# A change to a kernel

A Trainium2 kernel in raw Bass. Each change is traced through the code before it is run; then its result is given, and at the end why.

## The inputs

From the reference program:

~~~python
kernel_name = 'mk_decoder_preln_d1_seqx_r4_5ef8a4'
~~~

The reference program's inputs, by name, type and shape:

~~~text
x: float32 [16, 256, 512]
ctx_2048: float32 [16, 256, 512]
L0_attn_wq: float32 [512, 512]
L0_attn_wk: float32 [32, 512]
L0_attn_wv: float32 [32, 512]
L0_attn_wo: float32 [512, 512]
L0_attn_k_compress_w: float32 [8, 32]
L0_attn_v_compress_w: float32 [8, 32]
L0_attn_k_decompress_w: float32 [32, 8]
L0_attn_v_decompress_w: float32 [32, 8]
L0_xattn_w: float32 [512]
L0_xattn_u: float32 [512]
L0_ffn_w_gate: float32 [2048, 512]
L0_ffn_w_up: float32 [2048, 512]
L0_ffn_w_down: float32 [512, 2048]
L0_ffn_ln_weight: float32 [2048]
~~~

## The kernel

This version passes the check below. Parts that the changes do not touch are left out, as marked.

~~~python
import numpy as np
import concourse.bass as bass
from concourse import mybir
from concourse.alu_op_type import AluOpType as ALU
fp32 = mybir.dt.float32
bf16 = mybir.dt.bfloat16
ACT = mybir.ActivationFunctionType
AX = mybir.AxisListType
B, S, D = 16, 256, 512
H, HD, MLA = 16, 32, 8
I = 2048
P = 128
NT = S // P
NC = D // P
NI = I // P
BLK = 64
NW = S // BLK - 1
QUAD = P // HD
OUTS = 7 * BLK
# ... lines 20 to 24 left out
class Event:
    def __init__(self, nc, name, per=1, unit=1):
        self.sem, self.per, self.unit = nc.alloc_semaphore(name), per, unit
    def at(self, b, k=None):
        return self.unit * (self.per * b + (self.per if k is None else k + 1))
def build(nc, a, out, k_scratch, v_scratch):
    def sb(name, shape, dt=fp32):
        return nc.alloc_sbuf_tensor(name, shape, dt)
    ident = sb("ident", [P, P])
# ... lines 34 to 36 left out
    ln_eps = sb("ln_eps", [P, 2 * NT])
    rms_eps = sb("rms_eps", [P, 1])
    spare = sb("spare", [P, 1])
    warm = sb("warm", [P, 1])
    sum_eps = sb("sum_eps", [P, 1])
    wq_sb = sb("wq_sb", [P, NC, D])
    wo_sb = sb("wo_sb", [P, NC, D])
    w_up_gate = sb("w_up_gate", [P, 2, NC, I], bf16)
    w_down = sb("w_down", [P, NI, D], bf16)
# ... lines 46 to 49 left out
    grow_tab = sb("grow_tab", [P, NT, D])
# ... lines 51 to 59 left out
    wide = sb("wide", [P, 3, NC * S])
    xT, q_cos, q_sin = [wide[:, k, :].rearrange("p (c s) -> p c s", c=NC) for k in range(3)]
    heads_T = q_cos
    q_swap = xT
    ctx_T = sb("ctx_T", [P, NC, S])
    VALUES, KEYS = slice(0, NW * HD), slice(NW * HD, NW * HD + S)
    kv_b = sb("kv_b", [P, NW * HD + 3 * S])
    v_q = kv_b[:, VALUES].rearrange("p (t e) -> p t e", t=NW)
    cos_q, sin_q = [kv_b[:, NW * HD + n * S:NW * HD + (n + 1) * S] for n in (1, 2)]
    LAST = NW
    v_win = sb("v_win", [P, NW + 1, HD])
    k_win = sb("k_win", [P, S])
    ALL, HI = 0, 1
    one_win = sb("one_win", [P, 2, HD])
    arena = sb("arena", [P, NW * H * P])
    prob = arena[:, :].rearrange("p (k h q) -> p k h q", k=NW, h=H)
    tok = wide[:, 1, :].rearrange("p (t d) -> p t d", t=NT)
    tok_f = wide[:, 2, :].rearrange("p (t d) -> p t d", t=NT)
    both = (0, 1)
    rows = sb("rows", [P, 3, NT, D])
    x_rows = [rows[:, k] for k in range(3)]
    sums = sb("sums", [P, 6 * NC * S])
    GG = sums[:, 0:2 * NC * S].rearrange("p (c n s) -> p c n s", c=NC, n=2)
    state = sums[:, 2 * NC * S:2 * NC * S + 2 * NC * (S + 1)].rearrange("p (c n s) -> p c n s", c=NC, n=2)
    DEN, NUM = 0, 1
    at_soft = 2 * NC * S + 2 * NC * (S + 1)
    soft = sums[:, at_soft:at_soft + NC * OUTS].rearrange("p (c q) -> p c q", c=NC)
    amax = sb("amax", [P, 2, NT])
    q_tok = sb("q_tok", [P, NT, D], bf16)
    qT = sb("qT", [P, NC, S], bf16)
# ... lines 90 to 95 left out
    hid_w = work[:, 0:NT * I].rearrange("p (t n) -> p t n", t=NT)
    hid_q = work[:, NT * I:NT * I + NT * I // 2].bitcast(bf16).rearrange("p (t n) -> p t n", t=NT)
    hid_T = work[:, NT * I + NT * I // 2:].bitcast(bf16).rearrange("p (t c s) -> p t c s", t=NT, c=NI)
# ... lines 99 to 107 stand in the diff
        cursor[0] += n
        return arena[0:rows, at:at + n]
# ... lines 110 to 120 stand in the diff
    mats = [a["wgT"].rearrange("(c p) n -> c p n", p=P), a["wuT"].rearrange("(c p) n -> c p n", p=P),
            a["wdT"].rearrange("(k c p) n -> k p c n", p=P, c=NI // NC)]
    tern_dst = [w_up_gate[:, 0, :, :], w_up_gate[:, 1, :, :],
                w_down[:, :, :].rearrange("p (k c) n -> p k (c n)", k=NC)]
    GATE, UP, DOWN = 0, 1, 2
# ... lines 126 to 132 stand in the diff
        return bank[k][:, :].rearrange("p (c s) -> p c s", c=c)
    sc = {n: wkv_s[:, k, :] for k, n in enumerate(("grow", "decay", "u", "bonus", "shift"))}
    PAIRS = B // 2
    TOK_BANK = (1, 7)
    def event(name, per=1, unit=1):
# ... lines 138 to 145 stand in the diff
    xT_loaded, ctx_loaded = [event(n, unit=16) for n in ("xT_loaded", "ctx_loaded")]
# ... lines 147 to 155 stand in the diff
    key_kv, key_roped, grow_made, grow_kept = [event(n) for n in ("key_kv", "key_roped", "grow_made", "grow_kept")]
    key_grown, key_raw, key_ext = event("key_grown", 2), event("key_raw", 2), event("key_ext", 2)
    w_summed, w_round, w_bound, w_tern = [
# ... lines 159 to 166 left out
    q_turned = [event(f"q_turned{k}", unit=32) for k in both]
# ... lines 168 to 170 left out
        event(n, NC) for n in ("den_made", "num_made", "logged", "inverted", "weighted")]
    normed, wo_made = event("normed", 3 * NC), event("wo_made", NT)
    x1_set, x1_bn, x1_mv, x1_var, x1_rstd, x1_norm = [
        event(n, k) for n, k in (("x1_set", NT), ("x1_bn", NT), ("x1_mv", NT), ("x1_var", 1), ("x1_rstd", 1),
                                 ("x1_norm", NT))]
# ... lines 176 to 178 left out
        event(n, 2) for n in ("den_logged", "den_inverted", "refined", "y_part", "y_set")]
    y_T, x2_set, x2_bn, x2_mv, x2_var, x2_rstd = [
        event(n, k) for n, k in (("y_T", NT), ("x2_set", NT), ("x2_bn", NT), ("x2_mv", NT), ("x2_var", 1),
                                 ("x2_rstd", 1))]
    f_norm, f_peak, f_deq, f_scale, f_square, f_scaled, f_quant = [
        event(n, k) for n, k in (("f_norm", NT), ("f_peak", 3), ("f_deq", 2), ("f_scale", 1), ("f_square", 2),
                                 ("f_scaled", NT), ("f_quant", NT))]
# ... lines 186 to 190 left out
                                      ("h_scaled", 1), ("h_quant", 1))]
    down_made, out_set = event("down_made", NT), event("out_set", NT)
    hid_turned = [[event(f"hid_turned{t}{k}", unit=16) for k in both] for t in range(NT)]
# ... lines 194 to 209 stand in the diff
                sy.dma_start(k_scratch[2 * j + u, :, S:].rearrange("e (n s) -> n e s", n=2),
                             rope_rows[j % 2][0:2 * HD, u, :]).then_inc(trig_stored[j % 2].sem, 16)
        def load_weights(m, k):
            if m:
                sy.wait_ge(w_tern[m - 1].sem, w_tern[m - 1].at(0, k))
            dst = w_chunk(m, k)
            sy.dma_start(dst.rearrange("p (c n) -> p c n", n=D) if m == DOWN else dst, mats[m][k]).then_inc(
# ... lines 217 to 223 stand in the diff
            sy.dma_start(x_rows[b % 3], a["x"][b].rearrange("(t p) d -> p t d", p=P)).then_inc(res_loaded[b % 2].sem, 16)
        def load_queries(b):
            if b:
                sy.wait_ge(rotated.sem, rotated.at(b - 1))
            sy.dma_start(xT, a["xT"][b].rearrange("(c p) s -> p c s", p=P)).then_inc(xT_loaded.sem, 16)
        def load_keys(b):
            if b:
                sy.wait_ge(k_set.sem, k_set.at(b - 1))
                sy.wait_ge(v_set.sem, v_set.at(b - 1))
                sy.wait_ge(roped.sem, roped.at(b - 1))
            pair = b // 2
            sy.wait_ge(kv_stored[pair % 2].sem, kv_stored[pair % 2].at(pair // 2))
            sy.wait_ge(trig_stored[pair % 2].sem, trig_stored[pair % 2].at(pair // 2))
            sy.dma_start(kv_b[:, NW * HD:], k_scratch[b].unsqueeze(0).to_broadcast([QUAD, HD, 3 * S])).then_inc(
                kv_loaded.sem, 16)
            windows = bass.AP(v_scratch.tensor, v_scratch[b].offset, [[HD, P], [BLK * HD, NW], [1, HD]])
            sy.dma_start(v_q, windows).then_inc(kv_loaded.sem, 16)
        def load_values(b):
            if b:
                sy.wait_ge(joined.sem, joined.at(b - 1))
            sy.dma_start(ctx_T[:, :, :], a["ctxT"][b].rearrange("(c p) s -> p c s", p=P)).then_inc(ctx_loaded.sem, 16)
        def turn_queries(b, k):
            sy.wait_ge(roped.sem, roped.at(b, 2 * k + 1))
            sy.wait_ge(q_made.sem, q_made.at(b))
            to, of = [x[:, 2 * k:2 * k + 2, :] for x in (q_swap, q_sin)]
            for n in both:
                sy.dma_start(to[n:P:2], of[1 - n:P:2]).then_inc(q_turned[k].sem, 16)
        def turn_tokens(w):
            sy.wait_ge(f_quant.sem, f_quant.at(w))
            if w:
                sy.wait_ge(up_made.sem, up_made.at(w - 1))
            for t in range(NT):
                sy.dma_start(qT[:, :, t * P:(t + 1) * P], q_tok[:, t, :], transpose=True).then_inc(tok_T.sem, 16)
        def turn_hidden(f, t, k):
            sy.wait_ge(h_quant.sem, h_quant.at(f, t))
            if f:
                sy.wait_ge(down_made.sem, down_made.at(f - 1, t))
            half = slice(k * NI // 2, (k + 1) * NI // 2)
            sy.dma_start(hid_T[:, t, half, :], hid_q[:, t, k * I // 2:(k + 1) * I // 2], transpose=True).then_inc(
                hid_turned[t][k].sem, 16)
        def store(f, t):
            sy.wait_ge(out_set.sem, out_set.at(f, t))
            sy.dma_start(out[f].rearrange("(t p) d -> t p d", p=P)[t], x_rows[f % 3][:, t, :]).then_inc(out_stored[t].sem, 16)
        def next_queries(b):
            if b + 1 < B:
                load_queries(b + 1)
        def next_keys(b):
            if b + 1 < B:
                load_keys(b + 1)
        def next_residual(b):
            if b + 1 < B:
                load_residual(b + 1)
# ... lines 276 to 296 stand in the diff
            do_att, do_wkv, do_ffn = b < B, 0 <= w < B, f >= 0
            if do_att:
# ... lines 299 to 324 left out
                next_residual(b)
        for t in range(NT):
# ... lines 327 to 350 stand in the diff
            if j:
                te.wait_ge(key_raw.sem, key_raw.at(j - 1))
            te.matmul(bank[6][0:HD, :], grown_by[:, 0:HD], roped.rearrange("p u s -> p (u s)"), start=True,
                      stop=True).then_inc(key_grown.sem, 1)
            by = grown_by.rearrange("p (g e) -> p g e", g=2)
            for u in both:
                for t in range(NT):
                    n = u * NT + t
                    at = n * 2 * HD
                    last = te.matmul(bank[TOK_BANK[j % 2]][:, at:at + 2 * HD].rearrange("p (g e) -> p g e", g=2),
                                     roped[:, u, t * P:(t + 1) * P], by, start=n == 0, stop=True,
                                     skip_group_check=True)
            last.then_inc(key_grown.sem, 1)
        def column_means(dst, weights, made):
            for c in range(NC):
                last = te.matmul(dst, ones_mean, weights[:, c, :], start=c == 0, stop=c == NC - 1)
# ... lines 367 to 385 stand in the diff
            te.wait_ge(xT_loaded.sem, xT_loaded.at(b))
            if b == 0:
                te.wait_ge(wq_centred.sem, wq_centred.at(0))
                te.wait_ge(key_raw.sem, key_raw.at(PAIRS - 2))
            if b:
                te.wait_ge(x1_set.sem, x1_set.at(b - 1, k))
            for n in (2 * k, 2 * k + 1):
                for c in range(NC):
                    last = te.matmul(in_bank(k, 2)[:, n % 2, :], wq_sb[:, c, n * P:(n + 1) * P], xT[:, c, :],
                                     start=c == 0, stop=c == NC - 1)
            last.then_inc(q_made.sem, 1)
        def scores(b, c):
            if c == 0:
                if b:
                    te.wait_ge(exp_set.sem, exp_set.at(b - 1))
                else:
                    te.wait_ge(key_rows.sem, key_rows.at(PAIRS - 1))
# ... lines 403 to 407 left out
            for n in range(NW):
                window = slice(n * BLK, n * BLK + P)
                for j in range(QUAD):
                    head = slice(j * HD, (j + 1) * HD)
                    last = te.matmul(bank[j][:, n * P:(n + 1) * P], k_win[head, window], q_cos[head, c, window],
                                     start=True, stop=True, skip_group_check=True)
                    if n == NW - 1:
                        last.then_inc(scored.sem, 1)
        def four_heads(b, c, k, by):
            for n in range(NW):
                for j in range(QUAD):
                    te.matmul(bank[k][j * HD:(j + 1) * HD, n * P:(n + 1) * P], by(n), prob[:, n, QUAD * c + j, :],
                              start=n == 0, stop=True, skip_group_check=True)
            for j in range(QUAD):
                last = te.matmul(bank[k][j * HD:(j + 1) * HD, NW * P:OUTS], by(LAST), prob[:, NW - 1, QUAD * c + j, BLK:],
                                 start=False, stop=True, skip_group_check=True)
            return last
# ... lines 425 to 431 left out
        def attention_out(b, t):
# ... lines 433 to 435 left out
            for c in range(NC):
                last = te.matmul(bank[t][:, :], heads_T[:, c, t * P:(t + 1) * P], wo_sb[:, c, :],
                                 start=c == 0, stop=c == NC - 1)
            last.then_inc(wo_made.sem, 1)
        def wkv_keys(b):
            if b:
                te.wait_ge(x2_set.sem, x2_set.at(b - 1))
            for t in range(NT):
                te.wait_ge(x1_key.sem, x1_key.at(b, t))
                for c in range(NC):
                    last = te.transpose(in_bank(2 + c // 2, 2)[:, c % 2, t * P:(t + 1) * P],
                                        tok[:, t, c * P:(c + 1) * P], ident[:, :])
            last.then_inc(key_T.sem, 1)
        def wkv_back(w, t):
# ... lines 450 to 452 left out
            for c in range(NC):
                last = te.transpose(in_bank(3 - t, NC)[:, c, :], GG[:, c, NUM, t * P:(t + 1) * P], ident[:, :])
            last.then_inc(y_T.sem, 1)
        def gate_up(f, t, n):
            cols = slice(n * FN, (n + 1) * FN)
            for m, made in ((0, gate_made), (1, up_made)):
# ... lines 459 to 470 left out
                for c in range(NC):
                    last = te.matmul(bank[4 + k % 4][:, :], qT[:, c, t * P:(t + 1) * P], w_up_gate[:, m, c, cols],
                                     start=c == 0, stop=c == NC - 1)
                last.then_inc(made.sem, 1)
        def down(f, t, k):
# ... lines 476 to 479 left out
            for c in range(k * NI // 2, (k + 1) * NI // 2):
                last = te.matmul(bank[6 + t][:, :], hid_T[:, t, c, :], w_down[:, c, :],
                                 start=c == 0, stop=c == NI - 1)
            if k:
                last.then_inc(down_made.sem, 1)
        te.wait_ge(const_loads.sem, const_loads.at(0))
        te.wait_ge(win_set.sem, win_set.at(0))
        for i in range(B + 2):
# ... lines 488 to 528 left out
            if do_wkv:
                gate_up(w, 1, 0)
                gate_up(w, 1, 1)
# ... lines 532 to 538 stand in the diff
        def keep_raw(j):
            if j >= 2:
                se.wait_ge(kv_stored[j % 2].sem, kv_stored[j % 2].at(j // 2 - 1))
                se.wait_ge(key_ext.sem, key_ext.at(j - 2))
            se.wait_ge(key_grown.sem, key_grown.at(j, 0))
            se.copy(k_raw[j % 2], in_bank(6, 2)[0:HD]).then_inc(key_raw.sem, 1)
            se.wait_ge(key_raw.sem, key_raw.at(j, 0))
            se.dma_start(k_scratch[2 * j:2 * j + 2, :, 0:S].rearrange("u p n -> p u n"), k_raw[j % 2]).then_inc(
                kv_stored[j % 2].sem, 16)
            se.wait_ge(key_grown.sem, key_grown.at(j, 1))
            grown = bank[TOK_BANK[j % 2]][:, 0:4 * 2 * HD].rearrange("p (n g e) -> p g n e", n=4, g=2)
            se.copy(raw[j % 2], grown).then_inc(key_raw.sem, 1)
            se.wait_ge(key_raw.sem, key_raw.at(j))
            for u in both:
                se.dma_start(v_scratch[2 * j + u].rearrange("(t p) e -> p t e", p=P), v_raw[j % 2][:, u]).then_inc(
                    kv_stored[j % 2].sem, 16)
        def sum_weights(m, k):
            before = (m, k - 1) if k else (m - 1, NC - 1) if m else None
            if before:
                se.wait_ge(w_summed[before[0]].sem, w_summed[before[0]].at(0, before[1]))
            se.wait_ge(w_loaded[m][k].sem, w_loaded[m][k].at(0))
            se.activation(junk[:, :], w_chunk(m, k), ACT.Abs, accum_out=abs_sums[:, m, k:k + 1]).then_inc(
                w_summed[m].sem, 1)
        def wkv_tables():
# ... lines 563 to 572 stand in the diff
                se.wait_ge(grid_set.sem, grid_set.at(0))
            if b:
                se.wait_ge(num_made.sem, num_made.at(b - 1))
            se.activation(v_win[:, 0:NW, :], v_q, ACT.Identity, scale=grid[:, 0, 1:2], bias=grid[:, 2, 1:2]).then_inc(
                v_set.sem, 1)
            se.activation(v_win[BLK:P, LAST, :], v_q[BLK:P, NW - 1, :], ACT.Identity, scale=grid[BLK:P, 0, 1:2],
                          bias=grid[BLK:P, 2, 1:2]).then_inc(v_set.sem, 1)
            if b:
                se.wait_ge(scored.sem, scored.at(b - 1))
            se.activation(k_win[:, :], kv_b[:, KEYS], ACT.Identity, scale=grid[:, 0, 0:1], bias=grid[:, 2, 0:1]).then_inc(
                k_set.sem, 1)
        def probs(b, c):
            for j in range(QUAD):
                if b and c == 0 and j == 0:
                    se.wait_ge(num_made.sem, num_made.at(b - 1))
                elif c == 0 and j == 0:
                    for k in both:
                        se.wait_ge(trig_stored[k].sem, trig_stored[k].at(PAIRS // 2 - 1))
                        se.wait_ge(kv_stored[k].sem, kv_stored[k].at(PAIRS // 2 - 1))
                se.wait_ge(scored.sem, scored.at(b, QUAD * c + j))
                se.activation(prob[:, :, QUAD * c + j, :], bank[j][:, 0:NW * P].rearrange("p (k q) -> p k q", k=NW),
                              ACT.Sigmoid, scale=float(1.0 / np.sqrt(HD))).then_inc(prob_set.sem, 1)
        def logs(b, c):
# ... lines 596 to 598 left out
            se.activation(soft[:, c, :], bank[c][:, 0:OUTS], ACT.Ln, bias=sum_eps[:, :]).then_inc(
                logged.sem, 1)
        def inverses(b, c):
            se.wait_ge(logged.sem, logged.at(b, c))
            se.activation(soft[:, c, :], soft[:, c, :], ACT.Exp, scale=-1.0).then_inc(inverted.sem, 1)
        def wkv_logs(w, k):
            cs = slice(2 * k, 2 * k + 2)
            se.wait_ge(joined.sem, joined.at(w))
            se.activation(state[:, cs, DEN, 1:], GG[:, cs, DEN, :], ACT.Ln).then_inc(den_logged.sem, 1)
        def wkv_inverses(w, k):
            cs = slice(2 * k, 2 * k + 2)
            se.wait_ge(den_logged.sem, den_logged.at(w, k))
            se.activation(state[:, cs, DEN, 1:], state[:, cs, DEN, 1:], ACT.Exp, scale=-1.0).then_inc(
                den_inverted.sem, 1)
        def scale_tokens(w):
            se.wait_ge(f_norm.sem, f_norm.at(w))
            se.wait_ge(f_scale.sem, f_scale.at(w))
            for t in range(NT):
                se.activation(tok_f[:, t, :], tok_f[:, t, :], ACT.Copy, scale=amax[:, 1, t:t + 1]).then_inc(
                    f_scaled.sem, 1)
        def scale_hidden(f, t):
            se.wait_ge(z_set.sem, z_set.at(f, NF * t + NF - 1))
            se.wait_ge(h_scale.sem, h_scale.at(f, 4 * t + 3))
            se.activation(hid_w[:, t, :], hid_w[:, t, :], ACT.Copy, scale=col[t]["qscale"]).then_inc(h_scaled.sem, 1)
        def exps(b):
# ... lines 624 to 626 left out
            for c in range(NC):
                se.activation(GG[:, c, DEN, :], in_bank(2 + c // 2, 2)[:, c % 2, :], ACT.Exp,
                              bias=sc["shift"][:, c:c + 1]).then_inc(exp_set.sem, 1)
        def silu(f, t, n):
# ... lines 631 to 635 left out
            se.activation(gated[:, n % 2, :], bank[4 + 2 * (n % 2)][:, :], ACT.Silu,
                          scale=deq[:, 0, t:t + 1]).then_inc(silu_set.sem, 1)
        def squares(f, t, n):
            se.wait_ge(hid_set.sem, hid_set.at(f, NF * t + n))
            se.activation(gated[:, n % 2, :], hid[:, n % 2, :], ACT.Square,
                          accum_out=fs[:, t, n:n + 1]).then_inc(sq_set.sem, 1)
        for i in range(B + 2):
            b, w, f = i, i - 1, i - 2
# ... lines 644 to 654 stand in the diff
                probs(b, 1)
            if do_att:
# ... lines 657 to 697 left out
            if i == 0:
                sum_weights(UP, 0)
                sum_weights(UP, 1)
                sum_weights(UP, 2)
                sum_weights(UP, 3)
                sum_weights(DOWN, 0)
                sum_weights(DOWN, 1)
                sum_weights(DOWN, 2)
                sum_weights(DOWN, 3)
    def vector_program(ve):
        ve.memset(minus_half[:, :], -0.5).then_inc(eps_set.sem, 1)
        ve.memset(rms_eps[:, :], RMS_EPS).then_inc(eps_set.sem, 1)
# ... lines 710 to 733 stand in the diff
            ve.wait_ge(wq_mean.sem, wq_mean.at(0))
# ... lines 735 to 744 stand in the diff
            ve.wait_ge(key_rows.sem, key_rows.at(j))
            if j >= 2:
                ve.wait_ge(key_grown.sem, key_grown.at(j - 2))
            ve.tensor_tensor(roped_kv[j % 2], in_bank(4 + j % 2, 2)[0:3 * HD], rope_rows[j % 2], op=ALU.mult).then_inc(
                key_roped.sem, 1)
        def keys_ext(j):
            ve.wait_ge(key_raw.sem, key_raw.at(j))
            ve.tensor_reduce(ext[:, :, 0, 4 * j:4 * j + 4], raw[j % 2], AX.X, ALU.max).then_inc(key_ext.sem, 1)
            ve.tensor_reduce(ext[:, :, 1, 4 * j:4 * j + 4], raw[j % 2], AX.X, ALU.min, negate=True).then_inc(
                key_ext.sem, 1)
        def round_weights(m, k):
# ... lines 756 to 763 left out
            ve.tensor_scalar(tern_dst[m][:, k, :], w_chunk(m, k), MAGIC, None, ALU.subtract).then_inc(
                w_tern[m].sem, 1)
        def wkv_constants():
# ... lines 767 to 779 left out
            ve.memset(v_win[:, :, :], 0.0).then_inc(win_set.sem, 1)
        def window_ones():
            ve.memset(one_win[:, :, :], 0.0).then_inc(win_set.sem, 1)
            ve.wait_ge(win_set.sem, win_set.at(0, 0))
            ve.memset(one_win[:, ALL, :], 1.0).then_inc(win_set.sem, 1)
            ve.memset(one_win[BLK:P, HI, :], 1.0).then_inc(win_set.sem, 1)
        def weight_mean(m):
            ve.wait_ge(w_summed[m].sem, w_summed[m].at(0))
            ve.tensor_reduce(abs_sum[:, m:m + 1], abs_sums[:, m, :], AX.X, ALU.add).then_inc(w_col[m].sem, 1)
            ve.wait_ge(w_all[m].sem, w_all[m].at(0))
            ve.tensor_scalar(w_mean[:, m:m + 1], abs_tot[:, m:m + 1], 1.0 / (I * D), QUANT_EPS, ALU.mult,
                             ALU.max).then_inc(w_mean_set[m].sem, 1)
            ve.wait_ge(w_mean_set[m].sem, w_mean_set[m].at(0))
            ve.reciprocal(w_scale[:, m:m + 1], w_mean[:, m:m + 1]).then_inc(w_scale_set[m].sem, 1)
        def set_grid():
            both_ext = ext_all[:, :].rearrange("p (n m) -> p m n", m=2)
            ve.wait_ge(key_ext.sem, key_ext.at(PAIRS - 1))
# ... lines 797 to 802 left out
            ve.tensor_scalar(grid[:, 2, :], both_ext[:, 1, :], -1.0, None, ALU.mult).then_inc(grid_set.sem, 1)
            ve.wait_ge(grid_set.sem, grid_set.at(0, 2))
# ... lines 805 to 821 stand in the diff
            st, mv, rs = stats[name]
            ve.wait_ge(bn.sem, bn.at(b))
            ve.memset(spare[:, :], 0.0)
            for t in range(NT):
                ve.bn_aggr(mv[:, t, :], st[:, t, :]).then_inc(mv_done.sem, 1)
        def normalise(name, src, dst, done):
            st, mv, rs = stats[name]
            for t in range(NT):
                ve.tensor_scalar(dst[:, t, :], src[:, t, :], mv[:, t, 0:1], rs[:, t:t + 1],
                                 ALU.subtract, ALU.mult).then_inc(done.sem, 1)
        def keys_grid(b):
            ve.wait_ge(kv_loaded.sem, kv_loaded.at(b))
            for n, x in ((0, kv_b[:, KEYS]), (1, kv_b[:, VALUES])):
                ve.tensor_scalar(x, x, grid[:, 2, n:n + 1], grid[:, 1, n:n + 1], ALU.subtract, ALU.mult).then_inc(
                    kv_grid.sem, 1)
            ve.wait_ge(kv_grid.sem, kv_grid.at(b, 1))
            both_kv = kv_b[:, 0:NW * HD + S]
            ve.tensor_scalar(both_kv, both_kv, MAGIC, MAGIC + 255.0, ALU.add, ALU.min).then_inc(kv_grid.sem, 1)
            ve.wait_ge(kv_grid.sem, kv_grid.at(b, 2))
            ve.tensor_scalar(both_kv, both_kv, MAGIC, 0.0, ALU.subtract, ALU.max).then_inc(kv_grid.sem, 1)
        def rope(b, k):
# ... lines 843 to 846 left out
            for dst, by in ((q_cos, cos_q), (q_sin, sin_q)):
                ve.tensor_tensor(dst[:, 2 * k:2 * k + 2, :], in_bank(k, 2), by.unsqueeze(1).to_broadcast([P, 2, S]),
                                 op=ALU.mult).then_inc(roped.sem, 1)
        def rotate(b, k):
            ve.wait_ge(q_turned[k].sem, q_turned[k].at(b))
            half = slice(2 * k, 2 * k + 2)
            ve.tensor_tensor(q_cos[:, half, :], q_cos[:, half, :], q_swap[:, half, :], op=ALU.add).then_inc(
                rotated.sem, 1)
        def blend_windows(b, c):
            num, r = bank[c], soft[:, c, :]
# ... lines 857 to 862 left out
            ve.tensor_tensor(heads_T[:, c, BLK:S].rearrange("p (n q) -> p n q", q=BLK), two[:, :, 0, :],
                             two[:, :, 1, :], op=ALU.add).then_inc(normed.sem, 1)
        def residual(b):
            ve.wait_ge(res_loaded[b % 2].sem, res_loaded[b % 2].at(b // 2))
            for t in range(NT):
                ve.wait_ge(wo_made.sem, wo_made.at(b, t))
                ve.tensor_tensor(x_rows[b % 3][:, t, :], bank[t][:, :], x_rows[b % 3][:, t, :], op=ALU.add).then_inc(x1_set.sem, 1)
                ve.wait_ge(x1_set.sem, x1_set.at(b, t))
                ve.bn_stats(stats["att"][0][:, t, :], x_rows[b % 3][:, t, :]).then_inc(x1_bn.sem, 1)
        def att_norm(b):
            row_stats("att", b, x1_bn, x1_mv)
            ve.wait_ge(x1_rstd.sem, x1_rstd.at(b))
            normalise("att", x_rows[b % 3], tok, x1_norm)
# ... lines 876 to 880 left out
        def scan(w, n):
# ... lines 882 to 885 left out
            for c in range(NC):
                ve.tensor_tensor_scan(state[:, c, n, 1:S + 1], sc["decay"][:, c:c + 1].to_broadcast([P, S]),
                                      GG[:, c, n, :], 0.0, ALU.mult, ALU.add).then_inc(state_set.sem, 1)
        def join(w):
            ve.wait_ge(first_set.sem, first_set.at(w))
            ve.wait_ge(den_first.sem, den_first.at(0))
            for c in range(NC):
                ve.wait_ge(state_set.sem, state_set.at(w, NC + c))
                ve.scalar_tensor_tensor(GG[:, c], GG[:, c], sc["bonus"][:, c:c + 1], state[:, c, :, 0:S],
                                        op0=ALU.mult, op1=ALU.add).then_inc(joined.sem, 1)
        def refine(w, k):
            cs = slice(2 * k, 2 * k + 2)
# ... lines 898 to 900 left out
        def quotient(w, k):
# ... lines 902 to 904 left out
            ve.scalar_tensor_tensor(GG[:, cs, NUM, :], GG[:, cs, DEN, :], 2.0, GG[:, cs, NUM, :],
                                    op0=ALU.subtract, op1=ALU.mult).then_inc(y_set.sem, 1)
        def wkv_residual(w, t):
            ve.wait_ge(y_T.sem, y_T.at(w, t))
            ve.wait_ge(x1_set.sem, x1_set.at(w))
            ve.tensor_tensor(x_rows[w % 3][:, t, :], x_rows[w % 3][:, t, :], bank[3 - t][:, :], op=ALU.subtract).then_inc(
                x2_set.sem, 1)
        def wkv_norm(w):
            ve.wait_ge(x2_set.sem, x2_set.at(w))
            for t in range(NT):
                ve.bn_stats(stats["wkv"][0][:, t, :], x_rows[w % 3][:, t, :]).then_inc(x2_bn.sem, 1)
            row_stats("wkv", w, x2_bn, x2_mv)
        def wkv_quantise(w):
# ... lines 918 to 921 left out
            normalise("wkv", x_rows[w % 3], tok_f, f_norm)
# ... lines 923 to 940 left out
        def wkv_round(w):
# ... lines 942 to 944 left out
            for t in range(NT):
                ve.tensor_scalar(q_tok[:, t, :], tok_f[:, t, :], MAGIC, MAGIC, ALU.add, ALU.subtract).then_inc(
                    f_quant.sem, 1)
        def hidden(f, t, n):
# ... lines 949 to 955 left out
            ve.tensor_tensor(hid[:, n % 2, :], bank[4 + k % 4][:, :], gated[:, n % 2, :], op=ALU.mult).then_inc(
# ... lines 957 to 976 left out
        def hidden_round(f, t):
            ve.wait_ge(h_scaled.sem, h_scaled.at(f, t))
            if f:
                for k in both:
                    ve.wait_ge(hid_turned[t][k].sem, hid_turned[t][k].at(f - 1))
            ve.tensor_scalar(hid_q[:, t, :], hid_w[:, t, :], MAGIC, MAGIC, ALU.add, ALU.subtract).then_inc(
                h_quant.sem, 1)
        def output(f, t):
            ve.wait_ge(down_made.sem, down_made.at(f, t))
            ve.scalar_tensor_tensor(x_rows[f % 3][:, t, :], bank[6 + t][:, :], col[t]["deq"], x_rows[f % 3][:, t, :],
# ... lines 987 to 990 left out
        for i in range(B + 2):
            b, w, f = i, i - 1, i - 2
            do_att, do_wkv, do_ffn = b < B, 0 <= w < B, f >= 0
            if do_att:
                keys_grid(b)
                rope(b, 0)
                rope(b, 1)
                rotate(b, 0)
                rotate(b, 1)
            if i == 0:
                weight_mean(GATE)
                round_weights(GATE, 0)
                round_weights(GATE, 1)
                round_weights(GATE, 2)
                round_weights(GATE, 3)
            if do_wkv:
# ... lines 1007 to 1028 left out
            if i == 0:
                weight_mean(UP)
# ... lines 1031 to 1034 left out
                weight_mean(DOWN)
# ... lines 1036 to 1058 left out
    def pool_program(ge):
        for dst, src in ((ident_bf, "ident_bf"), (blend, "blend"), (wu, "wu")):
            ge.dma_start(dst.ap(), a[src]).then_inc(const_loads.sem, 16)
        ge.dma_start(w_row, a["w_row"].to_broadcast([P, D])).then_inc(const_loads.sem, 16)
        ge.dma_start(steps_t[:, :], a["steps_t"]).then_inc(const_loads.sem, 16)
        ge.wait_ge(eps_set.sem, eps_set.at(0))
        def row_rstd(name, b, mv_done, var, rstd):
            st, mv, rs = stats[name]
            ge.wait_ge(mv_done.sem, mv_done.at(b))
            n = mv.shape[1]
            ge.tensor_tensor(rs[:, :], mv[:, :, 1], ln_eps[:, 0:n], op=ALU.add).then_inc(var.sem, 1)
            ge.wait_ge(var.sem, var.at(b))
            ge.tensor_tensor(rs[:, :], rs[:, :], minus_half[:, 0:n], op=ALU.pow).then_inc(rstd.sem, 1)
        def weight_total(m):
# ... lines 1073 to 1082 stand in the diff
        def first_state(w):
            ge.wait_ge(ctx_loaded.sem, ctx_loaded.at(w))
            if w:
# ... lines 1086 to 1090 left out
        def key_steps(b):
            for t in range(NT):
# ... lines 1093 to 1095 left out
                ge.tensor_tensor(tok[:, t, :], tok[:, t, :], grow_tab[:, t, :], op=ALU.subtract).then_inc(x1_key.sem, 1)
        def weigh_hidden(f, t, n):
            cols = slice(n * FN, (n + 1) * FN)
# ... lines 1099 to 1118 left out
        def outputs(w, k):
            cs = slice(2 * k, 2 * k + 2)
# ... lines 1121 to 1124 left out
        ge.dma_start(wo_sb[:, :, :], a["woT"].rearrange("(c p) n -> p c n", p=P)).then_inc(large_loads.sem, 16)
        ge.dma_start(lnw[:, :], a["lnw"].to_broadcast([P, I])).then_inc(large_loads.sem, 16)
        ge.wait_ge(key_kv.sem, key_kv.at(PAIRS - 1))
# ... lines 1128 to 1135 stand in the diff
                outputs(w, 1)
            if do_att:
                weigh_windows(b, 0)
# ... lines 1139 to 1141 left out
            if do_wkv:
                row_rstd("wkv", w, x2_mv, x2_var, x2_rstd)
            if do_att:
                row_rstd("att", b, x1_mv, x1_var, x1_rstd)
                key_steps(b)
            if i == 0:
                weight_total(UP)
                weight_total(DOWN)
# ... lines 1150 to 1166 left out
def tables():
    inv_freq = (1.0 / 10000.0 ** (np.arange(0, HD, 2, dtype=np.float32) / HD)).astype(np.float32)
    freqs = np.outer(np.arange(S, dtype=np.float32), inv_freq).astype(np.float32)
# ... lines 1170 to 1174 left out
    t = np.arange(S, dtype=np.float32)
    return {
        "ident": np.eye(P, dtype=np.float32),
        "ident_bf": np.eye(P).astype(mybir.dt.np(bf16)),
        "rope_kv": np.concatenate([cos.T[PAIRED], -signed.T[PAIRED], np.ones((HD, S), np.float32)]),
# ... lines 1180 to 1182 left out
def kernel(**inputs):
# ... lines 1184 to 1197 left out
    arrays = {
        **tables(),
        "x": g["x"], "xT": g["x"].transpose(0, 2, 1), "ctxT": g["ctx_2048"].transpose(0, 2, 1),
        "wqT": g["L0_attn_wq"].reshape(H, HD, D)[:, PAIRED].reshape(D, D).T, "woT": g["L0_attn_wo"].T,
        "wkvT": np.concatenate([wk[PAIRED], wk[PAIRED], g["L0_attn_wv"]]).T,
        "squeeze_T": squeeze.T, "grow_k": grow_k, "grow_v": grow_v,
        "wu": np.stack([g["L0_xattn_w"].reshape(NC, P).T, g["L0_xattn_u"].reshape(NC, P).T], 1),
        "w_row": g["L0_xattn_w"].reshape(1, D),
# ... lines 1206 to 1212 left out
    out = nc.dram_tensor("out", (B, S, D), fp32, kind="ExternalOutput").ap()
# ... lines 1214 to 1218 left out
~~~

## The check

Each version is built for the chip and then run in the instruction-level simulator with its race detector on. The run must end, and the outputs must be finite and agree with the reference within bounds. A version can fail by a data race, a semaphore race, a deadlock, NaN or inf, wrong values, a read of memory that it has not written, or a refusal by the build. The simulator fills memory that was never written with NaN and refuses most reads of bytes that still belong to an earlier tile.

## Change 1, to the kernel above

~~~diff
--- before.py
+++ after.py
@@ -99,9 +99,11 @@
     fs = sb("fs", [P, NT, NF + 8])
     col_names = ("am", "ms", "rstd", "norm", "top", "inv", "qscale", "deq")
     col = [{n: fs[:, t, NF + k:NF + k + 1] for k, n in enumerate(col_names)} for t in range(NT)]
-    x_in = [rows[:, 0:2], wide[:, 1:3, :].rearrange("p u (t d) -> p u t d", t=NT)]
-    xT_in = [sums[:, k * 2 * NC * S:(k + 1) * 2 * NC * S].rearrange("p (u c s) -> p u c s", u=2, c=NC)
-             for k in range(3)]
+    xT_in = [buf.rearrange("p (c u s) -> p c u s", c=NC, u=2) for buf in
+             [sums[:, k * 2 * NC * S:(k + 1) * 2 * NC * S] for k in range(3)] +
+             [rows[:, 0:2].rearrange("p k t d -> p (k t d)"), wide[:, 1:3, :].rearrange("p k n -> p (k n)")]]
+    IN = len(xT_in)
+    KV, MEAN = slice(0, 3 * HD), slice(3 * HD, P)
     cursor = [0]
     def small(rows, n):
         at = cursor[0]
@@ -110,11 +112,14 @@
     w_row = small(P, D)
     roped_kv = [small(3 * HD, 2 * S).rearrange("p (u s) -> p u s", u=2) for k in both]
     rope_rows = [small(3 * HD, 2 * S).rearrange("p (u s) -> p u s", u=2) for k in both]
+    at_raw = cursor[0]
     k_raw = [small(HD, 2 * S).rearrange("p (u n) -> p u n", u=2) for k in both]
+    means = [arena[MEAN, at_raw + k * 2 * S:at_raw + (k + 1) * 2 * S] for k in both]
     raw = [small(P, 2 * 2 * NT * HD).rearrange("p (g n e) -> p g n e", g=2, n=2 * NT) for k in both]
     v_raw = [raw[k][:, 1].rearrange("p (u t) e -> p u t e", u=2) for k in both]
-    wkv_sb = small(P, NC * 3 * HD).rearrange("p (c n) -> p c n", c=NC)
+    wkv_sb = small(P, NC * P).rearrange("p (c n) -> p c n", c=NC)
     ones_mean = small(P, P)
+    spread_by = arena[MEAN, cursor[0]:cursor[0] + P]
     rope_kv = small(3 * HD, S)
     grown_by = small(3 * HD, 2 * HD)
     squeeze_T, grow_k, grow_v = small(2 * MLA, 3 * HD), small(2 * MLA, HD), small(2 * MLA, HD)
@@ -126,7 +131,7 @@
     def w_chunk(m, k):
         return work[:, k * I:(k + 1) * I]
     stats = {n: (sb(f"stats_{n}", [P, k, 6]), sb(f"mv_{n}", [P, k, 2]), sb(f"rstd_{n}", [P, k]))
-             for n, k in (("x", 2 * NT), ("att", NT), ("wkv", NT))}
+             for n, k in (("att", NT), ("wkv", NT))}
     bank = [nc.alloc_psum_tensor(f"bank{k}", [P, 512], fp32) for k in range(8)]
     bank_bf = [bank[k][:, :].bitcast(bf16) for k in range(8)]
     def in_bank(k, c):
@@ -138,8 +143,7 @@
         return Event(nc, name, per, unit)
     first_loads, large_loads = event("first_loads", 6, 16), event("large_loads", 2, 16)
     const_loads = event("const_loads", 5, 16)
-    x_loaded = [[event(f"x_loaded{k}{u}", unit=16) for u in both] for k in both]
-    x_in_loaded = [event(f"x_in_loaded{k}", 2, 16) for k in range(3)]
+    x_in_loaded = [event(f"x_in_loaded{k}", 2, 16) for k in range(IN)]
     trig_stored = [event(f"trig_stored{k}", 2, 16) for k in both]
     kv_stored = [event(f"kv_stored{k}", 3, 16) for k in both]
     w_loaded = [[event(f"w_loaded{m}{k}", unit=16) for k in range(NC)] for m in range(3)]
@@ -147,9 +151,10 @@
     kv_loaded = event("kv_loaded", 2, 16)
     res_loaded = [event(f"res_loaded{k}", unit=16) for k in both]
     out_stored = [event(f"out_stored{t}", unit=16) for t in range(NT)]
-    eps_set, win_set = event("eps_set", 5), event("win_set", 4)
-    key_bn, key_mv = event("key_bn", 2 * NT), event("key_mv", 2 * NT)
-    key_var, key_rstd, key_spread, key_rows = [event(n) for n in ("key_var", "key_rstd", "key_spread", "key_rows")]
+    eps_set, win_set = event("eps_set", 7), event("win_set", 4)
+    key_mean, key_spread, key_dev, key_square, key_var, key_log, key_rstd, key_rows = [
+        event(n) for n in ("key_mean", "key_spread", "key_dev", "key_square", "key_var", "key_log", "key_rstd",
+                           "key_rows")]
     wkv_mean, wkv_centred, wq_mean, wq_centred = [
         event(n) for n in ("wkv_mean", "wkv_centred", "wq_mean", "wq_centred")]
     wq_loaded = event("wq_loaded", unit=16)
@@ -194,16 +199,12 @@
     def sq_before(t, n):
         return (0, NF * t + n - 2) if n >= 2 else (1 - t, NF * (1 - t) + n + 2)
     def sync_program(sy):
-        def load_x(j, u):
-            if j >= 2:
-                sy.wait_ge(key_bn.sem, key_bn.at(j - 2))
-            sy.dma_start(x_in[j % 2][:, u], a["x"][2 * j + u].rearrange("(t p) d -> p t d", p=P)).then_inc(
-                x_loaded[j % 2][u].sem, 16)
-        def load_columns(j, u):
-            if j >= 3:
-                sy.wait_ge(key_kv.sem, key_kv.at(j - 3))
-            sy.dma_start(xT_in[j % 3][:, u], a["xT"][2 * j + u].rearrange("(c p) s -> p c s", p=P)).then_inc(
-                x_in_loaded[j % 3].sem, 16)
+        def load_columns(j):
+            if j >= IN:
+                sy.wait_ge(key_var.sem, key_var.at(j - IN))
+            for u in both:
+                sy.dma_start(xT_in[j % IN][:, :, u, :], a["xT"][2 * j + u].rearrange("(c p) s -> p c s", p=P)).then_inc(
+                    x_in_loaded[j % IN].sem, 16)
         def store_trig(j):
             sy.wait_ge(key_rows.sem, key_rows.at(j))
             for u in both:
@@ -217,7 +218,7 @@
                 w_loaded[m][k].sem, 16)
         def load_residual(b):
             if b == 0:
-                sy.wait_ge(key_bn.sem, key_bn.at(PAIRS - 2))
+                sy.wait_ge(key_var.sem, key_var.at(3))
             if b >= 3:
                 for t in range(NT):
                     sy.wait_ge(out_stored[t].sem, out_stored[t].at(b - 3))
@@ -276,21 +277,23 @@
         def next_values(b):
             if b + 1 < B:
                 load_values(b + 1)
-        for j in range(PAIRS):
-            for u in both:
-                load_x(j, u)
-                load_columns(j, u)
-            if j >= 2:
-                store_trig(j - 2)
-            if j == 3:
-                sy.dma_start(wq_sb[:, :, :], a["wqT"].rearrange("(c p) n -> p c n", p=P)).then_inc(wq_loaded.sem, 16)
-        load_queries(0)
-        load_keys(0)
-        load_residual(0)
-        for j in (PAIRS - 2, PAIRS - 1):
-            store_trig(j)
+        for j in range(IN):
+            load_columns(j)
         for k in range(NC):
             load_weights(GATE, k)
+        load_columns(5)
+        store_trig(0)
+        sy.dma_start(wq_sb[:, :, :], a["wqT"].rearrange("(c p) n -> p c n", p=P)).then_inc(wq_loaded.sem, 16)
+        load_columns(6)
+        store_trig(1)
+        load_columns(7)
+        load_queries(0)
+        load_residual(0)
+        store_trig(2)
+        store_trig(3)
+        load_keys(0)
+        for j in range(4, PAIRS):
+            store_trig(j)
         load_values(0)
         for i in range(B + 2):
             b, w, f = i, i - 1, i - 2
@@ -327,24 +330,27 @@
             sy.wait_ge(out_stored[t].sem, out_stored[t].at(B - 1))
     def tensor_program(te):
         def keys_project(j):
-            te.wait_ge(x_in_loaded[j % 3].sem, x_in_loaded[j % 3].at(j // 3))
+            te.wait_ge(x_in_loaded[j % IN].sem, x_in_loaded[j % IN].at(j // IN))
             if j == 0:
                 te.wait_ge(wkv_centred.sem, wkv_centred.at(0))
             if j >= 2:
                 te.wait_ge(key_roped.sem, key_roped.at(j - 2))
+                te.wait_ge(key_mean.sem, key_mean.at(j - 2))
             for c in range(NC):
-                last = te.matmul(in_bank(4 + j % 2, 2)[0:3 * HD], wkv_sb[:, c, :], xT_in[j % 3][:, :, c, :],
+                last = te.matmul(in_bank(4 + j % 2, 2), wkv_sb[:, c, :], xT_in[j % IN][:, c, :, :],
                                  start=c == 0, stop=c == NC - 1)
             last.then_inc(key_kv.sem, 1)
         def keys_spread(j):
-            st, mv, rs = stats["x"]
-            te.wait_ge(key_rstd.sem, key_rstd.at(j))
+            te.wait_ge(key_mean.sem, key_mean.at(j))
             if j >= 2:
-                te.wait_ge(key_rows.sem, key_rows.at(j - 2))
-            for n in range(2 * NT):
-                last = te.transpose(bank[2 + j % 2][0:3 * HD, n * P:(n + 1) * P],
-                                    rs[:, n:n + 1].to_broadcast([P, 3 * HD]), ident[:, :])
-            last.then_inc(key_spread.sem, 1)
+                te.wait_ge(key_log.sem, key_log.at(j - 2))
+            te.matmul(bank[2 + j % 2][:, :], spread_by, means[j % 2], start=True, stop=True).then_inc(key_spread.sem, 1)
+        def keys_var(j):
+            te.wait_ge(key_square.sem, key_square.at(j))
+            for c in range(NC):
+                last = te.matmul(in_bank(2 + j % 2, 2)[KV], ones_mean[:, KV], xT_in[j % IN][:, c, :, :],
+                                 start=c == 0, stop=c == NC - 1)
+            last.then_inc(key_var.sem, 1)
         def keys_grow(j):
             roped = roped_kv[j % 2]
             te.wait_ge(key_roped.sem, key_roped.at(j))
@@ -367,19 +373,22 @@
             last.then_inc(made.sem, 1)
         te.wait_ge(eps_set.sem, eps_set.at(0))
         te.wait_ge(first_loads.sem, first_loads.at(0))
-        column_means(bank[1][:, 0:3 * HD], wkv_sb, wkv_mean)
+        column_means(bank[1][:, KV], wkv_sb[:, :, KV], wkv_mean)
         te.matmul(bank[0][0:3 * HD, 0:HD], squeeze_T, grow_k, start=True, stop=True)
         te.matmul(bank[0][0:3 * HD, HD:2 * HD], squeeze_T, grow_v, start=False, stop=True,
                   skip_group_check=True).then_inc(grow_made.sem, 1)
-        for j in range(PAIRS + 1):
+        for j in range(PAIRS + 2):
             if j < PAIRS:
                 keys_project(j)
+            if j == 2:
+                te.wait_ge(grow_kept.sem, grow_kept.at(0))
+            if j >= 2:
+                keys_grow(j - 2)
+            if j < PAIRS:
                 keys_spread(j)
-            if j == 1:
-                te.wait_ge(grow_kept.sem, grow_kept.at(0))
-            if j:
-                keys_grow(j - 1)
-            if j == PAIRS - 2:
+            if 1 <= j <= PAIRS:
+                keys_var(j - 1)
+            if j == PAIRS - 1:
                 te.wait_ge(wq_loaded.sem, wq_loaded.at(0))
                 column_means(bank[0][:, :], wq_sb, wq_mean)
         def queries(b, k):
@@ -532,7 +541,7 @@
                 gate_up(w, 1, 2)
                 gate_up(w, 1, 3)
     def scalar_program(se):
-        se.dma_start(wkv_sb, a["wkvT"].rearrange("(c p) n -> p c n", p=P)).then_inc(first_loads.sem, 16)
+        se.dma_start(wkv_sb[:, :, KV], a["wkvT"].rearrange("(c p) n -> p c n", p=P)).then_inc(first_loads.sem, 16)
         for dst, src in ((squeeze_T, "squeeze_T"), (grow_k, "grow_k"), (grow_v, "grow_v"), (ident[:, :], "ident"),
                          (rope_kv, "rope_kv")):
             se.dma_start(dst, a[src]).then_inc(first_loads.sem, 16)
@@ -563,10 +572,37 @@
             se.wait_ge(wkv_const.sem, wkv_const.at(0))
             se.activation(sc["decay"], sc["decay"], ACT.Exp).then_inc(wkv_tabs.sem, 1)
             se.activation(sc["bonus"], sc["u"], ACT.Exp).then_inc(wkv_tabs.sem, 1)
-        for j in range(PAIRS):
-            keep_raw(j)
-            if j == 1:
+        def keys_mean(j):
+            se.wait_ge(key_kv.sem, key_kv.at(j))
+            if j >= 2:
+                se.wait_ge(key_spread.sem, key_spread.at(j - 2))
+            se.copy(means[j % 2], bank[4 + j % 2][MEAN, :]).then_inc(key_mean.sem, 1)
+        def keys_square(j):
+            se.wait_ge(key_dev.sem, key_dev.at(j))
+            se.activation(xT_in[j % IN], xT_in[j % IN], ACT.Square).then_inc(key_square.sem, 1)
+        def keys_rstd(j):
+            se.wait_ge(key_var.sem, key_var.at(j))
+            if j >= 2:
+                se.wait_ge(key_roped.sem, key_roped.at(j - 2))
+                se.wait_ge(trig_stored[j % 2].sem, trig_stored[j % 2].at(j // 2 - 1))
+            rows_of = rope_rows[j % 2]
+            se.activation(rows_of, in_bank(2 + j % 2, 2)[KV], ACT.Ln, bias=ln_eps[KV, 0:1]).then_inc(key_log.sem, 1)
+            se.wait_ge(key_log.sem, key_log.at(j))
+            se.activation(rows_of, rows_of, ACT.Exp, scale=-0.5).then_inc(key_rstd.sem, 1)
+        se.wait_ge(eps_set.sem, eps_set.at(0))
+        for j in range(PAIRS + 2):
+            if j < PAIRS:
+                keys_mean(j)
+            if 1 <= j <= PAIRS:
+                keys_rstd(j - 1)
+            if j < PAIRS:
+                keys_square(j)
+            if j >= 2:
+                keep_raw(j - 2)
+            if j == 2:
                 wkv_tables()
+            if 4 <= j < 8:
+                sum_weights(GATE, j - 4)
         def set_keys(b):
             se.wait_ge(kv_grid.sem, kv_grid.at(b))
             if b == 0:
@@ -644,11 +680,6 @@
             do_att, do_wkv, do_ffn = b < B, 0 <= w < B, f >= 0
             if do_att:
                 set_keys(b)
-            if i == 0:
-                sum_weights(GATE, 0)
-                sum_weights(GATE, 1)
-                sum_weights(GATE, 2)
-                sum_weights(GATE, 3)
             if do_att:
                 probs(b, 0)
             if do_att:
@@ -710,24 +741,18 @@
         ve.memset(sum_eps[:, :], SUM_EPS).then_inc(eps_set.sem, 1)
         ve.memset(ln_eps[:, :], LN_EPS).then_inc(eps_set.sem, 1)
         ve.memset(ones_mean, 1.0 / D).then_inc(eps_set.sem, 1)
-        def keys_stats(j):
-            st, mv, rs = stats["x"]
-            if j:
-                ve.wait_ge(key_mv.sem, key_mv.at(j - 1))
-            for u in both:
-                ve.wait_ge(x_loaded[j % 2][u].sem, x_loaded[j % 2][u].at(j // 2))
-                for t in range(NT):
-                    ve.bn_stats(st[:, NT * u + t, :], x_in[j % 2][:, u, t, :]).then_inc(key_bn.sem, 1)
-            ve.wait_ge(key_bn.sem, key_bn.at(j))
-            if j:
-                ve.wait_ge(key_rstd.sem, key_rstd.at(j - 1))
-            ve.memset(spare[:, :], 0.0)
-            for n in range(2 * NT):
-                ve.bn_aggr(mv[:, n, :], st[:, n, :]).then_inc(key_mv.sem, 1)
+        ve.memset(wkv_sb[:, :, MEAN], 1.0 / D).then_inc(eps_set.sem, 1)
+        ve.memset(spread_by, 1.0 / HD).then_inc(eps_set.sem, 1)
+        def keys_dev(j):
+            ve.wait_ge(key_spread.sem, key_spread.at(j))
+            ve.tensor_tensor(xT_in[j % IN].rearrange("p c u s -> p c (u s)"),
+                             xT_in[j % IN].rearrange("p c u s -> p c (u s)"),
+                             bank[2 + j % 2][:, :].unsqueeze(1).to_broadcast([P, NC, 2 * S]),
+                             op=ALU.subtract).then_inc(key_dev.sem, 1)
         def keys_centre():
             ve.wait_ge(wkv_mean.sem, wkv_mean.at(0))
-            ve.tensor_tensor(wkv_sb, wkv_sb, bank[1][:, 0:3 * HD].unsqueeze(1).to_broadcast([P, NC, 3 * HD]),
-                             op=ALU.subtract).then_inc(wkv_centred.sem, 1)
+            ve.tensor_tensor(wkv_sb[:, :, KV], wkv_sb[:, :, KV],
+                             bank[1][:, KV].unsqueeze(1).to_broadcast([P, NC, 3 * HD]), op=ALU.subtract).then_inc(wkv_centred.sem, 1)
             ve.wait_ge(grow_made.sem, grow_made.at(0))
             ve.tensor_copy(grown_by, bank[0][0:3 * HD, 0:2 * HD]).then_inc(grow_kept.sem, 1)
         def queries_centre():
@@ -735,10 +760,8 @@
             ve.tensor_tensor(wq_sb[:, :, :], wq_sb[:, :, :], bank[0][:, :].unsqueeze(1).to_broadcast([P, NC, D]),
                              op=ALU.subtract).then_inc(wq_centred.sem, 1)
         def keys_rope(j):
-            ve.wait_ge(key_spread.sem, key_spread.at(j))
-            if j >= 2:
-                ve.wait_ge(trig_stored[j % 2].sem, trig_stored[j % 2].at(j // 2 - 1))
-            ve.tensor_tensor(rope_rows[j % 2], in_bank(2 + j % 2, 2)[0:3 * HD],
+            ve.wait_ge(key_rstd.sem, key_rstd.at(j))
+            ve.tensor_tensor(rope_rows[j % 2], rope_rows[j % 2],
                              rope_kv.unsqueeze(1).to_broadcast([3 * HD, 2, S]), op=ALU.mult).then_inc(
                 key_rows.sem, 1)
             ve.wait_ge(key_kv.sem, key_kv.at(j))
@@ -805,17 +828,16 @@
             ve.reciprocal(grid[:, 1, :], grid[:, 0, :]).then_inc(grid_set.sem, 1)
         keys_centre()
         window_ones()
-        keys_stats(0)
-        for j in range(PAIRS + 1):
-            if j + 1 < PAIRS:
-                keys_stats(j + 1)
+        for j in range(PAIRS + 2):
+            if 1 <= j <= PAIRS:
+                keys_rope(j - 1)
             if j < PAIRS:
-                keys_rope(j)
-            if j:
-                keys_ext(j - 1)
+                keys_dev(j)
+            if j >= 2:
+                keys_ext(j - 2)
             if j == 2:
                 wkv_constants()
-            if j == PAIRS - 2:
+            if j == PAIRS - 1:
                 queries_centre()
         set_grid()
         def row_stats(name, b, bn, mv_done):
@@ -1073,10 +1095,7 @@
             ge.wait_ge(w_col[m].sem, w_col[m].at(0))
             ge.partition_all_reduce(abs_tot[:, m:m + 1], abs_sum[:, m:m + 1], P, bass.bass_isa.ReduceOp.add).then_inc(
                 w_all[m].sem, 1)
-        for j in range(PAIRS):
-            if j:
-                ge.wait_ge(key_spread.sem, key_spread.at(j - 1))
-            row_rstd("x", j, key_mv, key_var, key_rstd)
+        weight_total(GATE)
         ge.wait_ge(ext_col.sem, ext_col.at(0))
         ge.partition_all_reduce(ext_all[:, :], ext1[:, :], P, bass.bass_isa.ReduceOp.max).then_inc(
             ext_everywhere.sem, 1)
@@ -1128,8 +1147,6 @@
         for i in range(B + 2):
             b, w, f = i, i - 1, i - 2
             do_att, do_wkv, do_ffn = b < B, 0 <= w < B, f >= 0
-            if i == 0:
-                weight_total(GATE)
             if do_wkv:
                 first_state(w)
                 outputs(w, 0)
~~~

### Trace

1. Hunks in order.
- Buffers: `x_in` goes. `xT_in` becomes five `[p c u s]` views: three of `sums`, `rows[:, 0:2]` and `wide[:, 1:3]`. `IN`=5, `KV`=0:96, `MEAN`=96:128.
- Arena: `means` sits beside `k_raw`, `spread_by` beside `rope_kv`, and `wkv_sb` widens to NC*128.
- `stats["x"]` goes; events are renamed; `eps_set` goes from 5 to 7.
- Sync: `load_columns(j)`, new preamble order, `load_residual` waits `key_var.at(3)`.
- Tensor: projection gains 32 mean columns; `keys_spread` becomes a matmul; new `keys_var` into banks 2/3; the loop runs to PAIRS+2.
- Scalar: `keys_mean`, `keys_square`, `keys_rstd`; `sum_weights(GATE, ..)` moves into the preamble.
- Vector: two memsets, `keys_dev`, `keys_rope` changed, loop reordered.
- Pool: the `row_rstd("x", ..)` loop goes; `weight_total(GATE)` moves from the main loop to before `ge.wait_ge(ext_col.sem, ext_col.at(0))`.

2. Does the arena hold the small tiles? It has NW*H*P = 6144 columns. Sum: 512 + 1024 + 1024 + 1024 + 512 + 512 (`wkv_sb`) + 128 + 256 + 64 + 96 + 32 + 32 = 5216. `means` takes partitions 96..127 of the two `k_raw` column ranges, where `k_raw` holds 0..31. `spread_by` takes 96..127 of the first 128 columns of `rope_kv`, which holds 0..95. No bytes are shared.

3. Shapes of the views: 2*NC*S = 2048 columns; `sums` has 6144, `rows[:, 0:2]` is 2*2*512 = 2048, `wide[:, 1:3]` is 2*1024 = 2048. All five match `(c u s)`.

4. Who writes the new constants? Memsets are `minus_half`, `rms_eps`, `sum_eps`, `ln_eps`, `ones_mean`, then `wkv_sb[:, :, MEAN]` and `spread_by`: seven increments, equal to `eps_set` 7. TensorE, ScalarE and Pool all wait for it. The DMA to `wkv_sb[:, :, KV]` is disjoint from the `MEAN` memset.

5. Is the arithmetic sound? The projection gives 32 identical rows sum(x)/D on partitions 96..127. `spread_by` of 1/32 over K=32 rebuilds the mean on 128 partitions. `keys_dev` subtracts, `Square` squares, `ones_mean[:, KV]` averages into 96 partitions, and Ln then Exp with scale -0.5 gives rstd. `keys_dev` has one PSUM input and one SBUF input, within the one-PSUM-input limit that the Trainium skill's PSUM page states for VectorE. The ScalarE copy starts at partition 96 on both sides.

6. Do banks 2/3 conflict? `keys_spread(j)` and `keys_var(j)` share bank 2+j%2. `keys_var` waits `key_square(j)`, which follows `key_dev(j)`, the reader of the spread. `keys_spread(j)` waits `key_log.at(j - 2)`, the reader of the variance. Banks 4/5: `keys_project(j)` waits both `key_roped` and `key_mean` at j-2. Ordered.

7. Buffer reuse: `load_columns(5)` waits `key_var.at(0)`, the last reader of slot 0; 6 and 7 likewise. `load_residual(0)` overwrites `rows[:, 0]`, slot 3, after `key_var.at(3)`. `rope(0, ..)` overwrites slot 4 on VectorE after `keys_rope(4)`, which waits `key_rstd(4)`, itself behind `key_var(4)`. These close.

8. Does the preamble loop lock? At trip j=4 TensorE runs project(4) (needs roped 2, mean 2), grow(2) (needs raw 1), spread(4) (needs mean 4, log 2), var(3) (needs square 3). ScalarE trip 3 supplied rstd(2), square(3), keep_raw(1). rstd(2) needs `trig_stored[0].at(0)`; `store_trig(0)` is issued after `load_columns(5)`, which needs only key_var(0). VectorE trip 3 supplied rope(2), and its dev(3) precedes square(3). At trip 7 load_columns(7) needs key_var(2). `store_trig(4)` sits behind `load_keys(0)`, which needs kv_stored and trig_stored of pair 0, both early. The last trips 8 and 9 do var(7), rope(7), grow(7), keep_raw(7). The preamble loop drains on these four programs.

9. `sum_weights(GATE, 0..3)` on ScalarE trips 4..7 needs `w_loaded`, and those DMAs are issued unconditionally since `if m:` is false for GATE. The location of `junk` is in lines left out, so whether the earlier write overlaps something is not guessed.

10. Pool's moved call: who increments what it waits for, and when? `weight_total(m)` begins `ge.wait_ge(w_col[m].sem, w_col[m].at(0))`. `w_col[GATE]` is incremented only by `weight_mean` on VectorE: `ve.tensor_reduce(abs_sum[:, m:m + 1], ...).then_inc(w_col[m].sem, 1)`. The diff moves no call of `weight_mean(GATE)`; it remains at `if i == 0:` in the main loop, after `keys_grid(b)`, `rope` and `rotate`, hence after `set_grid()`.

11. What does VectorE need before reaching it? `set_grid()` takes `both_ext = ext_all[...]` and forms `grid` from it. `ext_all` is written by Pool: `ge.partition_all_reduce(ext_all[:, :], ext1[:, :], ...).then_inc(ext_everywhere.sem, 1)`. In the new order that instruction stands behind `weight_total(GATE)` in Pool's program. The line of `set_grid` that waits `ext_everywhere` falls in 797 to 802, left out; but the visible code uses `ext_all` there, the passing version needs that cross-engine order, and no other visible VectorE line takes the event. So VectorE waits in `set_grid` for Pool's reduction, and Pool waits for VectorE's `w_col[GATE]`, a later instruction of VectorE.

12. Can anything break the cycle? The early `sum_weights(GATE, ..)` only raises `w_summed`, which `weight_mean` reads; it does not raise `w_col`. Each engine has a single program, and a waiting engine does not issue past its wait. In the earlier order Pool did the ext reduction first and `weight_total(GATE)` only in trip i=0, so no cycle existed. Now it is closed on every schedule. ScalarE joins it, since `set_keys(0)` waits `kv_grid`, which VectorE raises after `set_grid`.

13. Weighing: the new data path, buffers and banks close with named waits, and any race before the stall would have to lie in the unseen `junk`. The certain fault is the Pool/VectorE cycle, met at the end of the key preamble on every run. The forecast is a deadlock, with VectorE held in `set_grid` and Pool held on `w_col[GATE]`.

Verdict before the run: it deadlocks (chance of passing: 3 in 100).

### Result

The version deadlocked.

~~~text
DeadlockException: Deadlock detected!
simulate(): machine quiescent with 12 timeline(s) still parked — deadlock:
  Core 0: DVE waits for PL, PL waits for DVE.
  Core 0: DVE is stuck at I-9248 (TensorTensor, kernel.py:822): ext_everywhere (Sem182) is 0 and must be >= 1. PL I-12726 (PartitionAllReduce, kernel.py:1100) would add 1, but comes 1 instruction after I-12724, where PL is stuck.
  Core 0: PL is stuck at I-12724 (PartitionAllReduce, kernel.py:1096): w_col0 (Sem165) is 0 and must be >= 1. DVE I-9277 (TensorReduce, kernel.py:811) would add 1, but comes 18 instructions after I-9248, where DVE is stuck.
  Core 0: ACT is stuck at I-7016 (EventSemaphore, just before kernel.py:612): kv_grid (Sem189) is 0 and must be >= 4. DVE I-9258 (TensorScalarPtr, kernel.py:857) would add 1, but comes 6 instructions after I-9248, where DVE is stuck; 63 more instructions would add to it.
  Core 0: PE i
~~~

## Trying a fix

Steps 10 to 12 found it: DVE I-9248 lacks ext_everywhere from PL I-12726, and PL I-12724 lacks w_col0 from DVE I-9277. Pool must reduce the extremes before weight_total(GATE); the first loop trip keeps weight_mean's place and the earlier ScalarE sums. The message is cut at PE.

~~~diff
--- before.py
+++ after.py
@@ -1096,5 +1096,4 @@
             ge.partition_all_reduce(abs_tot[:, m:m + 1], abs_sum[:, m:m + 1], P, bass.bass_isa.ReduceOp.add).then_inc(
                 w_all[m].sem, 1)
-        weight_total(GATE)
         ge.wait_ge(ext_col.sem, ext_col.at(0))
         ge.partition_all_reduce(ext_all[:, :], ext1[:, :], P, bass.bass_isa.ReduceOp.max).then_inc(
@@ -1148,4 +1147,6 @@
             b, w, f = i, i - 1, i - 2
             do_att, do_wkv, do_ffn = b < B, 0 <= w < B, f >= 0
+            if i == 0:
+                weight_total(GATE)
             if do_wkv:
                 first_state(w)
~~~

Pool now raises ext_everywhere before it waits for w_col0, so VectorE leaves set_grid and can reach weight_mean(GATE). No count changes. The remaining risk is what the stall hid: the unseen place of junk, the precision of the new variance path, and reuse of the five input buffers in the main loop. The printed waits cover that reuse, so a pass is expected. Chance of passing: 85 in 100.

The patched version passed the check.

The pass confirms the cycle and its cure; the patched version was not run on a chip. The patch cures the fault and adds no new wait. It gives up one part of the change, Pool's early `weight_total(GATE)`, and keeps the early `sum_weights(GATE, ..)`. The call could likely also stand directly after the reduction that raises `ext_everywhere`; no run tested that place, nor any hunk of the change alone.

## Why change 1 failed

The deciding rule is in the code and the message: a wait must not stand ahead of the increment that its own setter needs. Before the change, Pool's program order protected these lines, because the reduction of the extremes stood ahead of the main loop that held `weight_total(GATE)`. A chip would hang too (not run); the Trainium skill's page on debugging hangs names an unsatisfiable set of semaphore waits as a cause.

The trace in hindsight. Steps 10 to 12 decided it, and they hold.

Step 11 rested on left-out lines for the `ext_everywhere` wait inside `set_grid`; the message confirms it. Step 12 is confirmed for ScalarE through `kv_grid`. The deadlock left step 9's doubt about `junk` open; the patched version keeps the early `sum_weights`, and the check reported no race there.

To carry over. When a call that waits on another engine is moved earlier in one engine's program, find the instruction that raises its semaphore and check that neither this instruction nor anything it depends on, directly or through other engines, waits for an increment that now stands behind the moved call.
